# A change to a kernel

A Trainium2 kernel in raw Bass. Each change is traced through the code before it is run; then its result is given, and at the end why.

## The inputs

From the reference program:

~~~python
kernel_name = 'mk_gnn_preln_d2_gnn_r32_004d2e'
~~~

The reference program's inputs, by name, type and shape:

~~~text
x: float32 [3125, 64]
src: int32 [53125]
dst: int32 [53125]
edge_attr_32: float32 [53125, 32]
L0_gnn_w_q: float32 [64, 64]
L0_gnn_w_k: float32 [64, 64]
L0_gnn_w_v: float32 [64, 64]
L0_gnn_w_o: float32 [64, 64]
L0_gnn_ln1_g: float32 [64]
L0_gnn_ln1_b: float32 [64]
L0_gnn_ln2_g: float32 [64]
L0_gnn_ln2_b: float32 [64]
L0_gnn_ff1_w: float32 [64, 256]
L0_gnn_ff1_b: float32 [256]
L0_gnn_ff2_w: float32 [256, 64]
L0_gnn_ff2_b: float32 [64]
L1_gnn_We: float32 [64, 32]
L1_gnn_be: float32 [64]
L1_gnn_W1: float32 [64, 64]
L1_gnn_b1: float32 [64]
L1_gnn_W2: float32 [64, 64]
L1_gnn_b2: float32 [64]
~~~

## The kernel

This version passes the check below. Parts that the changes do not touch are left out, as marked.

~~~python
from contextlib import ExitStack
import concourse.bass as bass
from concourse import mybir
F32 = mybir.dt.float32
BF16 = mybir.dt.bfloat16
I32 = mybir.dt.int32
ALU = mybir.AluOpType
ACT = mybir.ActivationFunctionType
AX = mybir.AxisListType
ET = mybir.EngineType
N, D, H, FF, EC = 3125, 64, 4, 256, 32
E = 53125
HD = D // H
P = 128
NP, NT = 125, 25
TILES = -(-E // P)
G = 8
GROUPS = TILES // G
RING = 4
ROUNDS = GROUPS // RING
ACC_COLS = N + P
VD = D + H
EPS = 1e-5
DEN_EPS = 1e-16
assert TILES % G == 0 and GROUPS % RING == 0 and NP * NT == N
HALVES = [range(0, 13), range(13, NT)]
def blocks_of(size):
    return [(half, range(a, min(a + size, ts.stop))) for half, ts in enumerate(HALVES)
            for a in range(ts.start, ts.stop, size)]
TBLOCKS = blocks_of(4)
QBLOCKS = blocks_of(2)
OBLOCKS = blocks_of(8)
JOBS = {"xnT": TBLOCKS, "qkv": QBLOCKS, "den": blocks_of(NT), "recT": TBLOCKS, "attn": OBLOCKS, "xn2T": TBLOCKS,
        "ff1": [(half, ts, c) for half, ts in TBLOCKS for c in range(2)], "ff2": OBLOCKS,
        "h1T": TBLOCKS, "z1": TBLOCKS, "out": OBLOCKS}
ORDER = [("xnT", 0, "AV"), ("qkv", 0, "AV"), ("xnT", 1, "AV"), ("qkv", 1, "AV"),
# ... lines 37 to 40 left out
def number_jobs():
    table, n, emptied = {}, 0, {"A": 0, "V": 0}
    for name, half, engines in ORDER:
        for k in [k for k, job in enumerate(JOBS[name]) if job[0] == half]:
            engine = engines[k % len(engines)]
            emptied[engine] += 1
            table[name, k] = (n, emptied["A"], emptied["V"], engine)
            n += 1
    return table
NUMBERS = number_jobs()
BY_NUMBER = {v[0]: v for v in NUMBERS.values()}
def jobs_of(name, half, engine="AV"):
    return [(k, job[1:]) for k, job in enumerate(JOBS[name]) if job[0] == half and NUMBERS[name, k][3] in engine]
def last_of(name, half):
    return NUMBERS[name, jobs_of(name, half)[-1][0]]
PIECES = [HALVES[0], range(13, 19), range(19, NT)]
def build(nc, x, srcg, dstT, dstrow, eaT, wqkv, wo, ff1w, ff1b, ff2w, weT, w1T, w2T, cols, rows,
          q_table, kv_table, h_table, rel_table, out):
    with ExitStack() as ctx:
        def sb(name, shape, dt=F32):
            return ctx.enter_context(nc.sbuf_tensor(name, shape, dt))
        def psum(name, shape):
            return ctx.enter_context(nc.psum_tensor(name, shape, F32))
        def sem(name):
            return ctx.enter_context(nc.semaphore(name))
        iota_w = sb("iota_w", [P, P])
        iota_p = sb("iota_p", [P, 1])
        ident = sb("ident", [P, P])
        eps_col = sb("eps_col", [P, 1])
        zeros = sb("zeros", [P, D])
# ... lines 71 to 80 left out
        dstT_i = sb("dstT_i", [P, TILES], I32)
        base_i = sb("base_i", [P, TILES], I32)
        rel = sb("rel", [P, TILES])
        dst_rows = sb("dst_rows", [GROUPS, G, P], I32)
        rel_rows = sb("rel_rows", [GROUPS, G, P], BF16)
# ... lines 86 to 89 left out
        q_sb = sb("q_sb", [NP, NT, D])
        sq = q_sb
        rec_wide = cen
        kv_sb = sb("kv_sb", [NP, NT, 2 * D])
# ... lines 94 to 96 left out
        acc = sb("acc", [P, ACC_COLS])
# ... lines 98 to 114 left out
        ps_node = [psum(f"ps_node{b}", [P, 512]) for b in range(2)]
        banks = [t[:, :] for t in ps_node + ps_edge] + [t[:, a:a + 512] for t in ps_sum for a in (0, 512)]
        positions = ps_node[0][:, 0:P]
        weights = ps_node[1][:, 0:G * H]
        x_landed = [sem(f"x_landed{half}") for half in range(2)]
        weights_landed = sem("weights_landed")
        dst_landed = sem("dst_landed")
        dst_rows_landed = sem("dst_rows_landed")
        rel_stored = sem("rel_stored")
        rel_made = sem("rel_made")
        tables_stored = sem("tables_stored")
        h_stored = sem("h_stored")
        out_stored = sem("out_stored")
        idx_landed = [sem(f"idx_landed{b}") for b in range(RING)]
        kv_landed = [sem(f"kv_landed{b}") for b in range(RING)]
        qwin_landed = [sem(f"qwin_landed{b}") for b in range(RING)]
        drow_landed = [sem(f"drow_landed{b}") for b in range(RING)]
# ... lines 132 to 137 left out
        windows_made = sem("windows_made")
# ... lines 139 to 146 left out
        centred = sem("centred")
# ... lines 148 to 161 left out
        summed = sem("summed")
        added = sem("added")
# ... lines 164 to 167 left out
        summed1 = sem("summed1")
        added1 = sem("added1")
        def rounds(engine, body):
            body(0, True, False)
            with engine.Fori(1, ROUNDS - 1) as r:
                body(r, False, False)
            body(ROUNDS - 1, False, True)
        def by_nodes(engine, dst_rows, src_rows, signal, partitions=(0, 112, NP)):
            for a, b in zip(partitions, partitions[1:]):
                engine.dma_start(dst_rows[a:b], src_rows[a:b]).then_inc(signal, 16)
        def dram_nodes(table, ts):
            return table[0:N, :].rearrange("(p t) d -> p t d", t=NT)[:, ts.start:ts.stop, :]
        def sbuf_nodes(tensor, ts):
            return tensor[:, ts.start:ts.stop, :]
        def by_columns_of(tensor, ts):
            return tensor[0:D, 0:N].rearrange("d (p t) -> d t p", t=NT)[:, ts.start:ts.stop, :]
        def as_columns(bank, ts):
            return bank[0:D, 0:len(ts) * NP].rearrange("d (t p) -> d t p", p=NP)
        def halves_done(half):
            return half + 1
        block = ctx.enter_context(nc.Block())
        @block.sync
        def _(sp):
            for half, ts in enumerate(HALVES):
                by_nodes(sp, sbuf_nodes(x_sb, ts), dram_nodes(x, ts), x_landed[half])
            sp.dma_start(dst_rows[:, :, :], dstrow[:, :, :]).then_inc(dst_rows_landed, 16)
            sp.dma_start(dstT_i[:, :], dstT[:, :]).then_inc(dst_landed, 16)
            sp.dma_start(base_i[:, :], dstT[0:1, :].partition_broadcast(P)).then_inc(dst_landed, 16)
            for b in range(RING):
                sp.dma_start(idx[b][:, :], srcg[b]).then_inc(idx_landed[b], 16)
                sp.dma_start(ea[b][:, :, :], eaT[b]).then_inc(ea_landed[b], 16)
            sp.wait_ge(rel_made, 1)
            sp.dma_start(rel_table[:, :], rel_rows[:, :, :].rearrange("g j e -> g (j e)")).then_inc(rel_stored, 16)
            sp.wait_ge(rel_stored, 16)
            for b in range(RING):
                sp.dma_start(drow[b][:, :], rel_table[b:b + 1, :].partition_broadcast(P)).then_inc(drow_landed[b], 16)
            sp.wait_ge(consts_made, 1)
            sp.dma_start(q_table[N:N + P, :], zeros[:, :]).then_inc(tables_stored, 16)
            for ts in PIECES:
                last_job = max(k for k, (_, us) in enumerate(QBLOCKS) if us.start < ts.stop)
                _, n_act, n_dve, _ = NUMBERS["qkv", last_job]
                sp.wait_ge(emptied_act, n_act)
                sp.wait_ge(emptied_dve, n_dve)
                by_nodes(sp, dram_nodes(q_table, ts), sbuf_nodes(q_sb, ts), tables_stored)
                by_nodes(sp, dram_nodes(kv_table, ts), sbuf_nodes(kv_sb, ts), tables_stored)
            def load_windows(group, b, slot_free):
                _, bases = nc.values_load_multi_w_load_instructions(
                    base_i[0:1, bass.ds(group * G, G)], engines=[ET.SP], min_val=0, max_val=N - 1,
                    skip_runtime_bounds_check_because="dst is a node's number, the first of a tile never padding")
                slot_free()
                for j in range(G):
                    sp.dma_start(qwin[b][:, j, :], q_table[bass.ds(bases[j], P), :]).then_inc(qwin_landed[b], 16)
            sp.wait_ge(tables_stored, 16 * TABLE_DMAS)
            sp.wait_ge(dst_landed, 32)
            for b in range(RING):
                load_windows(b, b, lambda: None)
            def next_inputs(r, first, last):
                if last:
                    return
                for b in range(RING):
# ... lines 228 to 240 left out
            for half, ts in enumerate(HALVES):
                sp.wait_ge(normed, 2 * 3 + halves_done(half))
                by_nodes(sp, dram_nodes(h_table, ts), sbuf_nodes(h_sb, ts), h_stored)
            def next_inputs1(r, first, last):
                if last:
                    return
                for b in range(RING):
                    group = r * RING + b
                    sp.wait_ge(hg_landed[b], 16 * G * (r + 1))
                    sp.dma_start(idx[b][:, :], srcg[bass.ds(group + RING, 1)].rearrange("a p j -> (a p) j")
                                 ).then_inc(idx_landed[b], 16)
                    sp.wait_ge(emb_made, group + 1)
                    sp.dma_start(ea[b][:, :, :], eaT[bass.ds(group + RING, 1)].rearrange("a c j e -> (a c) j e")
                                 ).then_inc(ea_landed[b], 16)
            rounds(sp, next_inputs1)
            for k, (_, ts) in enumerate(OBLOCKS):
                sp.wait_ge(emptied_dve, NUMBERS["out", k][2])
                by_nodes(sp, dram_nodes(out, ts), sbuf_nodes(h_sb, ts), out_stored)
            sp.wait_ge(out_stored, 32 * len(OBLOCKS))
        @block.gpsimd
        def _(pool):
            nc.gpsimd.iota(iota_w[:, :], [[1, P]], base=0, channel_multiplier=0,
                           allow_small_or_imprecise_dtypes=True).then_inc(iotas_made, 1)
            nc.gpsimd.iota(iota_p[:, :], [[0, 1]], base=0, channel_multiplier=1,
                           allow_small_or_imprecise_dtypes=True).then_inc(iotas_made, 1)
            def load(dst, src):
                pool.dma_start(dst, src).then_inc(weights_landed, 16)
            load(cols_sb[:, :], cols[:, :])
            load(wqkv_sb[:, :], wqkv[:, :])
            load(wo_sb[:, :], wo[:, :])
            load(ff1w_sb[:, :], ff1w[:, :])
            load(ff1b_sb[:, :], ff1b[:, :])
            load(ff2w_sb[:, :, :], ff2w[:, :].rearrange("(c p) n -> p c n", p=P))
            load(rows_sb[:, :, :], rows[:, :, :].partition_broadcast(P))
            load(weT_sb[:, :], weT[:, :])
            load(w1T_sb[:, :], w1T[:, :])
            load(w2T_sb[:, :], w2T[:, :])
            pool.wait_ge(iotas_made, 2)
            nc.gpsimd.memset(acc[0:D, :], 0.0).then_inc(acc_cleared, 1)
            pool.wait_ge(acc_cleared, 1)
            nc.gpsimd.memset(acc[D:VD, :], DEN_EPS).then_inc(acc_cleared, 1)
            pool.wait_ge(acc_cleared, 2)
            pool.wait_ge(weights_landed, 16 * WEIGHT_DMAS)
            for half, ts in enumerate(HALVES):
                pool.wait_ge(centred, halves_done(half))
                nc.gpsimd.tensor_tensor(sbuf_nodes(x_sb, ts), sbuf_nodes(x_sb, ts),
                                        rows_sb[0:NP, 0:1, :].to_broadcast([NP, len(ts), D]),
                                        ALU.add).then_inc(x_biased, 1)
            def gather(r, b, table, width, landed):
                for j in range(G):
                    pool.indirect_dma_start(
                        out=kv[b][:, j, 0:width], out_offset=None, in_=table,
                        in_offset=bass.IndirectOffsetOnAxis(ap=idx[b][:, j:j + 1], axis=0)).then_inc(landed[b], 16)
            def gather_kv(r, first, last):
                for b in range(RING):
                    pool.wait_ge(idx_landed[b], 16 * (r + 1))
                    if not first:
                        pool.wait_ge(vals_made, (r - 1) * RING + b + 1)
                    pool.sem_inc(gathers_begun, 1)
                    gather(r, b, kv_table[:, :], 2 * D, kv_landed)
            pool.wait_ge(tables_stored, 16 * TABLE_DMAS)
            rounds(pool, gather_kv)
            def gather_h(r, first, last):
                for b in range(RING):
                    pool.wait_ge(idx_landed[b], 16 * (ROUNDS + r + 1))
                    if not first:
                        pool.wait_ge(message_made, (r - 1) * RING + b + 1)
                    pool.sem_inc(gathers_begun, 1)
                    gather(r, b, h_table[:, :], D, hg_landed)
            pool.wait_ge(x_biased, 2)
            for half, ts in enumerate(HALVES):
                pool.wait_ge(centred, 2 * 2 + halves_done(half))
                nc.gpsimd.tensor_tensor(sbuf_nodes(x1_sb, ts), sbuf_nodes(x1_sb, ts), sbuf_nodes(x_sb, ts),
                                        ALU.add).then_inc(residual_made, 1)
            pool.wait_ge(h_stored, 64)
            rounds(pool, gather_h)
        @block.tensor
        def _(pe):
            def emptied(job):
                _, n_act, n_dve, _ = job
                if n_act:
                    pe.wait_ge(emptied_act, n_act)
                if n_dve:
                    pe.wait_ge(emptied_dve, n_dve)
            def bank_of(name, k):
                n = NUMBERS[name, k][0]
                if n >= len(banks):
                    emptied(BY_NUMBER[n - len(banks)])
                return banks[n % len(banks)]
            def transposes(name, half, source, norm):
                pe.wait_ge(normed, 2 * norm + halves_done(half))
                for k, (ts,) in jobs_of(name, half):
                    bank = bank_of(name, k)
                    for i, t in enumerate(ts):
                        last = nc.tensor.transpose(bank[0:D, i * NP:(i + 1) * NP], source[:, t, :],
                                                   ident[0:NP, 0:NP])
                    last.then_inc(bank_filled, 1)
            def by_columns(name, half, source, weights_sb, width):
                for k, (ts,) in jobs_of(name, half):
                    bank = bank_of(name, k)
                    for i, t in enumerate(ts):
                        last = nc.tensor.matmul(bank[0:NP, i * width:(i + 1) * width],
                                                source[:, t * NP:(t + 1) * NP], weights_sb[:, :],
                                                start=True, stop=True)
                    last.then_inc(bank_filled, 1)
            pe.wait_ge(consts_made, 1)
            pe.wait_ge(weights_landed, 16 * WEIGHT_DMAS)
            for half in range(2):
                transposes("xnT", half, cen, 1)
                emptied(last_of("xnT", half))
                by_columns("qkv", half, xnT, wqkv_sb, 3 * D)
            def expand(r, b, first):
                group = r * RING + b
                pe.wait_ge(spread_made, group + 1)
                pe.wait_ge(qwin_landed[b], 16 * G * (r + 1))
                if not (first and b < 2):
                    pe.wait_ge(prod_made, group - 1)
                for j in range(G):
                    last = nc.tensor.matmul(ps_edge[b % 2][:, j * D:(j + 1) * D], spread[b % 2][:, j, :],
                                            qwin[b][:, j, :], start=True, stop=True)
                last.then_inc(spread_used, 1)
            def edges0(r, first, last_round):
                if first:
                    expand(0, 0, True)
                for b in range(RING):
# ... lines 366 to 368 left out
                    elif not last_round:
                        expand(r + 1, 0, False)
                    pe.wait_ge(vals_made, group + 1)
                    pe.wait_ge(weights_made, group + 1)
                    pe.wait_ge(collect_made, group + 1)
                    if not (first and b < 2):
                        pe.wait_ge(added, G * (group - 1))
                    for j in range(G):
                        last = nc.tensor.matmul(ps_sum[b % 2][0:VD, j * P:(j + 1) * P], vals[b % 2][:, j, :],
                                                collect[b % 2][:, j, :], start=True, stop=True)
                    last.then_inc(summed, 1)
            emptied(last_of("qkv", 1))
            rounds(pe, edges0)
            pe.wait_ge(added, G * GROUPS)
            for half in range(2):
                for k, (ts,) in jobs_of("den", half):
                    bank = bank_of("den", k)
                    for i, t in enumerate(ts):
                        last = nc.tensor.matmul(bank[0:NP, i * H:(i + 1) * H], acc[D:VD, t:N:NT],
                                                ident[D:VD, D:VD], start=True, stop=True)
                    last.then_inc(bank_filled, 1)
            for half in range(2):
                pe.wait_ge(rec_widened, halves_done(half))
                for k, (ts,) in jobs_of("recT", half):
                    bank = bank_of("recT", k)
                    for i, t in enumerate(ts):
                        last = nc.tensor.transpose(bank[0:D, i * NP:(i + 1) * NP],
                                                   rec_wide[:, t, :],
                                                   ident[0:NP, 0:NP])
                    last.then_inc(bank_filled, 1)
            for half in range(2):
                emptied(last_of("recT", half))
                by_columns("attn", half, mT, wo_sb, D)
            def ff1(half):
                for k, (ts, c) in jobs_of("ff1", half):
                    bank = bank_of("ff1", k)
                    emptied(NUMBERS["xn2T", k // 2])
                    nc.tensor.matmul(bank[:, 0:len(ts) * NP], ff1w_sb[:, c * P:(c + 1) * P],
                                     xnT[:, ts.start * NP:ts.stop * NP], start=True, stop=True
                                     ).then_inc(bank_filled, 1)
            def ff2(half):
                emptied(last_of("ff1", half))
                for k, (ts,) in jobs_of("ff2", half):
                    bank = bank_of("ff2", k)
                    for i, t in enumerate(ts):
                        for c in range(2):
                            last = nc.tensor.matmul(bank[0:NP, i * D:(i + 1) * D], ffT[:, c, t * NP:(t + 1) * NP],
                                                    ff2w_sb[:, c, :], start=(c == 0), stop=(c == 1))
                    last.then_inc(bank_filled, 1)
            transposes("xn2T", 0, cen, 2)
            ff1(0)
            transposes("xn2T", 1, cen, 2)
            ff2(0)
            ff1(1)
            ff2(1)
            for half in range(2):
                transposes("h1T", half, h_sb, 3)
            def embed(r, b, first):
                group = r * RING + b
                pe.wait_ge(ea_landed[b], 16 * (r + 1))
                if not (first and b < 2):
                    pe.wait_ge(message_made, group - 1)
                for j in range(G):
                    last = nc.tensor.matmul(ps_edge[b % 2][:, j * D:(j + 1) * D], ea[b][:, j, :],
                                            weT_sb[:, :], start=True, stop=True)
                last.then_inc(emb_made, 1)
            def edges1(r, first, last_round):
                if first:
                    embed(0, 0, True)
                for b in range(RING):
                    group = r * RING + b
                    if b + 1 < RING:
                        embed(r, b + 1, first)
                    elif not last_round:
                        embed(r + 1, 0, False)
                    pe.wait_ge(relu_made, group + 1)
                    pe.wait_ge(collect1_made, group + 1)
                    if not (first and b < 2):
                        pe.wait_ge(added1, G * (group - 1))
                    for j in range(G):
                        last = nc.tensor.matmul(ps_sum[b % 2][0:D, j * P:(j + 1) * P], vals[b % 2][:, j, 0:D],
                                                collect[b % 2][:, j, :], start=True, stop=True)
                    last.then_inc(summed1, 1)
            emptied(last_of("h1T", 1))
            rounds(pe, edges1)
            pe.wait_ge(added1, G * GROUPS)
            for half in range(2):
                for k, (ts,) in jobs_of("z1", half):
                    bank = bank_of("z1", k)
                    nc.tensor.matmul(bank[0:D, 0:len(ts) * NP], w1T_sb[:, :],
                                     by_columns_of(acc, ts), start=True, stop=True).then_inc(bank_filled, 1)
            for half in range(2):
                emptied(last_of("z1", half))
                by_columns("out", half, mT, w2T_sb, D)
        @block.scalar
        def _(act):
            def squares(n, half):
                ts = HALVES[half]
                act.wait_ge(centred, 2 * n + halves_done(half))
                nc.scalar.activation(sbuf_nodes(sq, ts), sbuf_nodes(cen, ts), ACT.Square).then_inc(squared, 1)
            def deviations(n, half):
                ts = HALVES[half]
                act.wait_ge(variance_ready, 2 * n + halves_done(half))
                nc.scalar.activation(stat[:, 3, ts.start:ts.stop], stat[:, 2, ts.start:ts.stop], ACT.Sqrt,
                                     bias=eps_col[0:NP, :], scale=1.0 / D).then_inc(deviation_ready, 1)
            def fetch_sqrt():
                nc.scalar.activation(set_scratch[:, :], eps_col[:, :], ACT.Sqrt)
            def filled(name, k):
                n = NUMBERS[name, k][0]
                act.wait_ge(bank_filled, n + 1)
                return banks[n % len(banks)]
            def scaled_transpose(name, k, ts, g, b):
                bank = filled(name, k)
                nc.scalar.activation(xnT[:, ts.start * NP:ts.stop * NP], bank[0:D, 0:len(ts) * NP],
                                     ACT.Identity, bias=cols_sb[:, b:b + 1], scale=cols_sb[:, g:g + 1]
                                     ).then_inc(emptied_act, 1)
            act.wait_ge(consts_made, 1)
            fetch_sqrt()
            squares(0, 0)
# ... lines 488 to 493 left out
            deviations(1, 1)
            act.wait_ge(weights_landed, 16 * WEIGHT_DMAS)
            for half in range(2):
                for k, (ts,) in jobs_of("xnT", half, "A"):
# ... lines 498 to 504 left out
            def make_spread(r, b, first):
                group = r * RING + b
                act.wait_ge(drow_landed[b], 16 * (r + 1))
                nc.scalar.activation(away[b % 2][:, :], drow[b][:, :], ACT.Abs,
                                     bias=minus_p[:, :]).then_inc(away_made, 1)
                if not (first and b < 2):
                    act.wait_ge(spread_used, group - 1)
                act.wait_ge(away_made, group + 1)
                nc.scalar.activation(spread[b % 2][:, :, :].rearrange("p j e -> p (j e)"), away[b % 2][:, :], ACT.Relu,
                                     bias=1.0, scale=-1.0).then_inc(spread_made, 1)
            def exps(r, first, last):
                if first:
                    make_spread(0, 0, True)
                for b in range(RING):
# ... lines 519 to 521 left out
                    elif not last:
                        make_spread(r + 1, 0, False)
                    act.wait_ge(alpha_made, group + 1)
                    if not (first and b == 0):
                        act.wait_ge(vals_made, group)
                    nc.scalar.activation(weights, alpha[b % 2][:, :], ACT.Exp).then_inc(exp_made, 1)
                    if not (first and b < 2):
                        act.wait_ge(summed, group - 1)
                    nc.scalar.activation(vals[b % 2][:, :, D:VD],
                                         alpha[b % 2][:, :].rearrange("p (j h) -> p j h", h=H),
                                         ACT.Exp).then_inc(weights_made, 1)
            act.wait_ge(emptied_act, last_of("qkv", 1)[1])
            act.wait_ge(emptied_dve, last_of("qkv", 1)[2])
            rounds(act, exps)
            def relu_of(k, ts, c):
                bank = filled("ff1", k)
                nc.scalar.activation(ffT[:, c, ts.start * NP:ts.stop * NP], bank[:, 0:len(ts) * NP], ACT.Relu,
                                     bias=ff1b_sb[:, c:c + 1]).then_inc(emptied_act, 1)
            fetch_sqrt()
            for half, ts in enumerate(HALVES):
                act.wait_ge(emptied_dve, last_of("den", half)[2])
                nc.scalar.activation(sbuf_nodes(rec_wide, ts).rearrange("p t (h c) -> p t h c", c=HD),
                                     sbuf_nodes(rec, ts).unsqueeze(3).to_broadcast([NP, len(ts), H, HD]),
# ... lines 545 to 569 left out
                                         ).then_inc(emptied_act, 1)
            def relus(r, first, last):
                for b in range(RING):
                    group = r * RING + b
                    act.wait_ge(message_made, group + 1)
                    if not (first and b < 2):
                        act.wait_ge(summed1, group - 1)
                    nc.scalar.activation(vals[b % 2][:, :, 0:D], prod[b % 2][:, :, :],
                                         ACT.Relu).then_inc(relu_made, 1)
            rounds(act, relus)
            for half in range(2):
                for k, (ts,) in jobs_of("z1", half, "A"):
                    bank = filled("z1", k)
# ... lines 583 to 585 left out
        def _(dve):
            done = [0]
            def link(ins):
                done[0] += 1
                ins.then_inc(dve_chain, 1)
                dve.wait_ge(dve_chain, done[0])
# ... lines 592 to 597 left out
            def over_features(column, ts):
                return stat[:, column, ts.start:ts.stop].unsqueeze(2).to_broadcast([NP, len(ts), D])
            def norm_centre(half, source):
                ts = HALVES[half]
                link(nc.vector.tensor_reduce(stat[:, 0, ts.start:ts.stop], sbuf_nodes(source, ts), AX.X, ALU.add))
                nc.vector.scalar_tensor_tensor(sbuf_nodes(cen, ts), over_features(0, ts), -1.0 / D,
                                               sbuf_nodes(source, ts), ALU.mult, ALU.add).then_inc(centred, 1)
            def norm_variance(n, half):
                ts = HALVES[half]
                dve.wait_ge(squared, 2 * n + halves_done(half))
                nc.vector.tensor_reduce(stat[:, 2, ts.start:ts.stop], sbuf_nodes(sq, ts), AX.X,
                                        ALU.add).then_inc(variance_ready, 1)
            def norm_scale(n, half, result, op0, scalar):
                ts = HALVES[half]
                dve.wait_ge(deviation_ready, 2 * n + halves_done(half))
                link(nc.vector.reciprocal(stat[:, 4, ts.start:ts.stop], stat[:, 3, ts.start:ts.stop]))
                nc.vector.scalar_tensor_tensor(sbuf_nodes(result, ts), sbuf_nodes(cen, ts), scalar,
                                               over_features(4, ts), op0, ALU.mult).then_inc(normed, 1)
            def filled(name, k):
                n = NUMBERS[name, k][0]
                dve.wait_ge(bank_filled, n + 1)
                return banks[n % len(banks)]
            dve.wait_ge(dst_rows_landed, 16)
            nc.vector.tensor_tensor(rel_rows[:, :, :], dst_rows[:, :, :],
                                    dst_rows[:, :, 0:1].to_broadcast([GROUPS, G, P]), ALU.subtract
                                    ).then_inc(rel_made, 1)
            dve.wait_ge(x_landed[0], 32)
            norm_centre(0, x_sb)
            dve.wait_ge(x_landed[1], 32)
            norm_centre(1, x_sb)
            norm_variance(0, 0)
            norm_variance(0, 1)
# ... lines 630 to 633 left out
            norm_variance(1, 0)
            dve.wait_ge(normed, 2)
            norm_centre(1, h_sb)
            norm_scale(1, 0, cen, ALU.mult, 1.0)
            norm_variance(1, 1)
            norm_scale(1, 1, cen, ALU.mult, 1.0)
            dve.wait_ge(dst_landed, 32)
            nc.vector.tensor_tensor(rel[:, :], dstT_i[:, :], base_i[:, :], ALU.subtract).then_inc(windows_made, 1)
            dve.wait_ge(weights_landed, 16 * WEIGHT_DMAS)
            def scaled_transposes(name, half, g, b):
                for k, (ts,) in jobs_of(name, half, "V"):
                    bank = filled(name, k)
                    nc.vector.tensor_scalar(xnT[:, ts.start * NP:ts.stop * NP], bank[0:D, 0:len(ts) * NP],
                                            cols_sb[:, g:g + 1], cols_sb[:, b:b + 1], ALU.mult, ALU.add
                                            ).then_inc(emptied_dve, 1)
            for half in range(2):
                scaled_transposes("xnT", half, 0, 1)
                for k, (ts,) in jobs_of("qkv", half, "V"):
                    bank = filled("qkv", k)
                    view = bank[0:NP, 0:len(ts) * 3 * D].rearrange("p (t c) -> p t c", c=3 * D)
                    nc.vector.tensor_scalar(sbuf_nodes(q_sb, ts), view[:, :, 0:D], HD ** -0.5, None, ALU.mult)
                    nc.vector.tensor_copy(sbuf_nodes(kv_sb, ts), view[:, :, D:3 * D]).then_inc(emptied_dve, 1)
            dve.wait_ge(emptied_act, last_of("qkv", 1)[1])
            dve.wait_ge(emptied_dve, last_of("qkv", 1)[2])
            dve.wait_ge(windows_made, 1)
            link(nc.vector.tensor_copy(positions, iota_w[:, :]))
            def make_collect(r, b, first, used, made):
                group = r * RING + b
                if not (first and b < 2):
                    dve.wait_ge(used, group - 1)
                nc.vector.tensor_tensor(collect[b % 2][:, :, :],
                                        positions.unsqueeze(1).to_broadcast([P, G, P]),
                                        rel[:, bass.ds(group * G, G)].unsqueeze(2).to_broadcast([P, G, P]),
                                        ALU.is_equal).then_inc(made, 1)
            def add_windows(group, b, rows, was_summed, was_added, none_before):
                _, bases = nc.values_load_multi_w_load_instructions(
                    base_i[0:1, bass.ds(group * G, G)], engines=[ET.DVE], min_val=0, max_val=N - 1,
                    skip_runtime_bounds_check_because="dst is a node's number, the first of a tile never padding")
                dve.wait_ge(was_summed, group + 1)
                for j in range(G):
                    if not (none_before and j == 0):
                        dve.wait_ge(was_added, group * G + j)
                    window = acc[0:rows, bass.ds(bases[j], P)]
                    nc.vector.tensor_tensor(window, window, ps_sum[b % 2][0:rows, j * P:(j + 1) * P],
                                            ALU.add).then_inc(was_added, 1)
            def edges0(r, first, last_round):
                for b in range(RING):
# ... lines 681 to 687 left out
                    dve.wait_ge(prod_made, group + 1)
                    if not (first and b < 2):
                        dve.wait_ge(weights_made, group - 1)
                    nc.vector.tensor_reduce(alpha[b % 2][:, :],
                                            prod[b % 2][:, :, :].rearrange("p j (h c) -> p (j h) c", c=HD),
                                            AX.X, ALU.add).then_inc(alpha_made, 1)
                    last_group = last_round and b == RING - 1
                    if not (first and b == 0 or last_group):
                        add_windows(group - 1, (b - 1) % 2, VD, summed, added, first and b == 1)
                    dve.wait_ge(exp_made, group + 1)
                    if not (first and b < 2):
                        dve.wait_ge(summed, group - 1)
                    nc.vector.tensor_tensor(vals[b % 2][:, :, 0:D].rearrange("p j (h c) -> p j h c", c=HD),
                                            kv[b][:, :, D:2 * D].rearrange("p j (h c) -> p j h c", c=HD),
                                            weights.rearrange("p (j h) -> p j h", h=H).unsqueeze(3)
                                            .to_broadcast([P, G, H, HD]),
                                            ALU.mult).then_inc(vals_made, 1)
                    if last_group:
                        add_windows(group - 1, (b - 1) % 2, VD, summed, added, False)
            dve.wait_ge(acc_cleared, 2)
            rounds(dve, edges0)
            add_windows(GROUPS - 1, (RING - 1) % 2, VD, summed, added, False)
            for half in range(2):
                for k, (ts,) in jobs_of("den", half, "V"):
                    bank = filled("den", k)
                    nc.vector.reciprocal(sbuf_nodes(rec, ts),
                                         bank[0:NP, 0:len(ts) * H].rearrange("p (t h) -> p t h", h=H)
                                         ).then_inc(emptied_dve, 1)
            dve.wait_ge(added, G * GROUPS)
            for half in range(2):
                for k, (ts,) in jobs_of("recT", half, "V"):
# ... lines 719 to 722 left out
            def add_banks(name, half, result, other):
                for k, (ts,) in jobs_of(name, half, "V"):
                    bank = filled(name, k)
                    nc.vector.tensor_tensor(sbuf_nodes(result, ts),
                                            bank[0:NP, 0:len(ts) * D].rearrange("p (t d) -> p t d", d=D),
                                            sbuf_nodes(other, ts), ALU.add).then_inc(emptied_dve, 1)
            def relus_of(half):
                for k, (ts, c) in jobs_of("ff1", half, "V"):
                    bank = filled("ff1", k)
                    nc.vector.tensor_scalar(ffT[:, c, ts.start * NP:ts.stop * NP], bank[:, 0:len(ts) * NP],
                                            ff1b_sb[:, c:c + 1], 0.0, ALU.add, ALU.max).then_inc(emptied_dve, 1)
# ... lines 734 to 758 left out
            for half in range(2):
                for k, (ts,) in jobs_of("h1T", half, "V"):
                    bank = filled("h1T", k)
                    nc.vector.tensor_copy(by_columns_of(acc, ts), as_columns(bank, ts)).then_inc(emptied_dve, 1)
            dve.wait_ge(centred, 8)
            nc.vector.tensor_tensor(x_sb[:, :, :], x_sb[:, :, :], rows_sb[0:NP, 1:2, :].to_broadcast([NP, NT, D]),
                                    ALU.add).then_inc(b2_added, 1)
            dve.wait_ge(emptied_act, last_of("h1T", 1)[1])
            dve.wait_ge(emptied_dve, last_of("h1T", 1)[2])
            link(nc.vector.tensor_copy(positions, iota_w[:, :]))
            def edges1(r, first, last_round):
                for b in range(RING):
                    group = r * RING + b
# ... lines 772 to 783 left out
            for half in range(2):
                for k, (ts,) in jobs_of("z1", half, "V"):
                    bank = filled("z1", k)
                    nc.vector.tensor_scalar(mT[:, ts.start * NP:ts.stop * NP], bank[0:D, 0:len(ts) * NP],
                                            cols_sb[:, 4:5], 0.0, ALU.add, ALU.max).then_inc(emptied_dve, 1)
            dve.wait_ge(b2_added, 1)
            for half in range(2):
                add_banks("out", half, h_sb, x_sb)
WEIGHT_DMAS = 10
TABLE_DMAS = 1 + 4 * len(PIECES)
def kernel(**inputs):
    import numpy as _np
    import concourse.bacc as _bacc
    from concourse import mybir as _mybir
    from concourse.bass_utils import run_bass_kernel_spmd as _run
    a = {k: _np.asarray(v) for k, v in inputs.items()}
    edges = TILES * P
    def padded(v, fill):
        return _np.concatenate([v, _np.full((edges - E,) + v.shape[1:], fill, v.dtype)])
    src, dst = padded(a["src"], 0), padded(a["dst"], -1)
    edge_attr = padded(a["edge_attr_32"], 0)
    wqkv = _np.concatenate([a["L0_gnn_w_q"], a["L0_gnn_w_k"], a["L0_gnn_w_v"]], axis=1)
    laid = {
        "x": a["x"],
        "srcg": src.reshape(GROUPS, G, P).transpose(0, 2, 1),
        "dstT": dst.reshape(TILES, P).T,
        "dstrow": dst.reshape(GROUPS, G, P),
        "eaT": _np.concatenate([edge_attr.reshape(GROUPS, G, P, EC).transpose(0, 3, 1, 2),
                                _np.ones((GROUPS, 1, G, P), edge_attr.dtype)], axis=1),
        "wqkv": wqkv,
        "wo": a["L0_gnn_w_o"],
        "ff1w": a["L0_gnn_ff1_w"], "ff1b": a["L0_gnn_ff1_b"].reshape(2, P).T, "ff2w": a["L0_gnn_ff2_w"],
        "weT": _np.concatenate([a["L1_gnn_We"].T, a["L1_gnn_be"][None]]),
        "w1T": a["L1_gnn_W1"].T, "w2T": a["L1_gnn_W2"].T,
        "cols": _np.stack([a["L0_gnn_ln1_g"], a["L0_gnn_ln1_b"], a["L0_gnn_ln2_g"], a["L0_gnn_ln2_b"],
                           a["L1_gnn_b1"]], axis=1),
        "rows": _np.stack([a["L0_gnn_ff2_b"], a["L1_gnn_b2"]])[None],
    }
    nc = _bacc.Bacc("TRN2", target_bir_lowering=False, num_devices=1)
    arrays, args = {}, []
    for name, v in laid.items():
        v = _np.ascontiguousarray(v)
        arrays[f"in_{name}"] = v
        args.append(nc.dram_tensor(f"in_{name}", v.shape, _mybir.dt.from_np(v.dtype), kind="ExternalInput").ap())
    f32 = _mybir.dt.float32
    tables = [nc.dram_tensor("q_table", (ACC_COLS, D), f32, kind="Internal").ap(),
              nc.dram_tensor("kv_table", (N, 2 * D), f32, kind="Internal").ap(),
              nc.dram_tensor("h_table", (N, D), f32, kind="Internal").ap(),
              nc.dram_tensor("rel_table", (GROUPS, G * P), _mybir.dt.bfloat16, kind="Internal").ap()]
    out = nc.dram_tensor("out_0", (N, D), f32, kind="ExternalOutput").ap()
    build(nc, *args, *tables, out)
    r = _run(nc, [arrays], core_ids=[0])
    return r.results[0]["out_0"]
~~~

## The check

Each version is built for the chip and then run in the instruction-level simulator with its race detector on. The run must end, and the outputs must be finite and agree with the reference within bounds. A version can fail by a data race, a semaphore race, a deadlock, NaN or inf, wrong values, a read of memory that it has not written, or a refusal by the build. The simulator fills memory that was never written with NaN and refuses most reads of bytes that still belong to an earlier tile.

## Change 1, to the kernel above

~~~diff
--- before.py
+++ after.py
@@ -16,12 +16,15 @@
 TILES = -(-E // P)
 G = 8
 GROUPS = TILES // G
+PART = 2
+PARTS = G // PART
 RING = 4
 ROUNDS = GROUPS // RING
 ACC_COLS = N + P
 VD = D + H
 EPS = 1e-5
 DEN_EPS = 1e-16
+WARM = (4, 3, 2, 3, 0)
 assert TILES % G == 0 and GROUPS % RING == 0 and NP * NT == N
 HALVES = [range(0, 13), range(13, NT)]
 def blocks_of(size):
@@ -122,7 +125,8 @@
         dst_rows_landed = sem("dst_rows_landed")
         rel_stored = sem("rel_stored")
         rel_made = sem("rel_made")
-        tables_stored = sem("tables_stored")
+        kv_stored = sem("kv_stored")
+        q_stored = sem("q_stored")
         h_stored = sem("h_stored")
         out_stored = sem("out_stored")
         idx_landed = [sem(f"idx_landed{b}") for b in range(RING)]
@@ -202,14 +206,14 @@
             for b in range(RING):
                 sp.dma_start(drow[b][:, :], rel_table[b:b + 1, :].partition_broadcast(P)).then_inc(drow_landed[b], 16)
             sp.wait_ge(consts_made, 1)
-            sp.dma_start(q_table[N:N + P, :], zeros[:, :]).then_inc(tables_stored, 16)
+            sp.dma_start(q_table[N:N + P, :], zeros[:, :]).then_inc(q_stored, 16)
             for ts in PIECES:
                 last_job = max(k for k, (_, us) in enumerate(QBLOCKS) if us.start < ts.stop)
                 _, n_act, n_dve, _ = NUMBERS["qkv", last_job]
                 sp.wait_ge(emptied_act, n_act)
                 sp.wait_ge(emptied_dve, n_dve)
-                by_nodes(sp, dram_nodes(q_table, ts), sbuf_nodes(q_sb, ts), tables_stored)
-                by_nodes(sp, dram_nodes(kv_table, ts), sbuf_nodes(kv_sb, ts), tables_stored)
+                by_nodes(sp, dram_nodes(kv_table, ts), sbuf_nodes(kv_sb, ts), kv_stored)
+                by_nodes(sp, dram_nodes(q_table, ts), sbuf_nodes(q_sb, ts), q_stored)
             def load_windows(group, b, slot_free):
                 _, bases = nc.values_load_multi_w_load_instructions(
                     base_i[0:1, bass.ds(group * G, G)], engines=[ET.SP], min_val=0, max_val=N - 1,
@@ -217,7 +221,7 @@
                 slot_free()
                 for j in range(G):
                     sp.dma_start(qwin[b][:, j, :], q_table[bass.ds(bases[j], P), :]).then_inc(qwin_landed[b], 16)
-            sp.wait_ge(tables_stored, 16 * TABLE_DMAS)
+            sp.wait_ge(q_stored, 16 * (1 + 2 * len(PIECES)))
             sp.wait_ge(dst_landed, 32)
             for b in range(RING):
                 load_windows(b, b, lambda: None)
@@ -298,7 +302,7 @@
                         pool.wait_ge(vals_made, (r - 1) * RING + b + 1)
                     pool.sem_inc(gathers_begun, 1)
                     gather(r, b, kv_table[:, :], 2 * D, kv_landed)
-            pool.wait_ge(tables_stored, 16 * TABLE_DMAS)
+            pool.wait_ge(kv_stored, 16 * 2 * len(PIECES))
             rounds(pool, gather_kv)
             def gather_h(r, first, last):
                 for b in range(RING):
@@ -316,6 +320,10 @@
             rounds(pool, gather_h)
         @block.tensor
         def _(pe):
+            def keep_warm(products):
+                for _ in range(products):
+                    nc.tensor.matmul(ps_node[1][:, :], ident[:, :],
+                                     iota_w[:, :].unsqueeze(1).to_broadcast([P, 4, P]), start=True, stop=True)
             def emptied(job):
                 _, n_act, n_dve, _ = job
                 if n_act:
@@ -345,6 +353,8 @@
                     last.then_inc(bank_filled, 1)
             pe.wait_ge(consts_made, 1)
             pe.wait_ge(weights_landed, 16 * WEIGHT_DMAS)
+            pe.wait_ge(centred, 3)
+            keep_warm(WARM[0])
             for half in range(2):
                 transposes("xnT", half, cen, 1)
                 emptied(last_of("xnT", half))
@@ -376,16 +386,18 @@
                     for j in range(G):
                         last = nc.tensor.matmul(ps_sum[b % 2][0:VD, j * P:(j + 1) * P], vals[b % 2][:, j, :],
                                                 collect[b % 2][:, j, :], start=True, stop=True)
-                    last.then_inc(summed, 1)
+                        if j % PART == PART - 1:
+                            last.then_inc(summed, 1)
             emptied(last_of("qkv", 1))
             rounds(pe, edges0)
+            keep_warm(WARM[1])
             pe.wait_ge(added, G * GROUPS)
             for half in range(2):
                 for k, (ts,) in jobs_of("den", half):
                     bank = bank_of("den", k)
                     for i, t in enumerate(ts):
-                        last = nc.tensor.matmul(bank[0:NP, i * H:(i + 1) * H], acc[D:VD, t:N:NT],
-                                                ident[D:VD, D:VD], start=True, stop=True)
+                        last = nc.tensor.transpose(bank[0:NP, i * H:(i + 1) * H], acc[D:VD, t:N:NT],
+                                                   ident[D:VD, D:VD])
                     last.then_inc(bank_filled, 1)
             for half in range(2):
                 pe.wait_ge(rec_widened, halves_done(half))
@@ -415,6 +427,7 @@
                             last = nc.tensor.matmul(bank[0:NP, i * D:(i + 1) * D], ffT[:, c, t * NP:(t + 1) * NP],
                                                     ff2w_sb[:, c, :], start=(c == 0), stop=(c == 1))
                     last.then_inc(bank_filled, 1)
+            keep_warm(WARM[4])
             transposes("xn2T", 0, cen, 2)
             ff1(0)
             transposes("xn2T", 1, cen, 2)
@@ -441,6 +454,8 @@
                         embed(r, b + 1, first)
                     elif not last_round:
                         embed(r + 1, 0, False)
+                    if last_round and b == RING - 1:
+                        keep_warm(WARM[2])
                     pe.wait_ge(relu_made, group + 1)
                     pe.wait_ge(collect1_made, group + 1)
                     if not (first and b < 2):
@@ -448,9 +463,11 @@
                     for j in range(G):
                         last = nc.tensor.matmul(ps_sum[b % 2][0:D, j * P:(j + 1) * P], vals[b % 2][:, j, 0:D],
                                                 collect[b % 2][:, j, :], start=True, stop=True)
-                    last.then_inc(summed1, 1)
+                        if j % PART == PART - 1:
+                            last.then_inc(summed1, 1)
             emptied(last_of("h1T", 1))
             rounds(pe, edges1)
+            keep_warm(WARM[3])
             pe.wait_ge(added1, G * GROUPS)
             for half in range(2):
                 for k, (ts,) in jobs_of("z1", half):
@@ -526,7 +543,7 @@
                         act.wait_ge(vals_made, group)
                     nc.scalar.activation(weights, alpha[b % 2][:, :], ACT.Exp).then_inc(exp_made, 1)
                     if not (first and b < 2):
-                        act.wait_ge(summed, group - 1)
+                        act.wait_ge(summed, PARTS * (group - 1))
                     nc.scalar.activation(vals[b % 2][:, :, D:VD],
                                          alpha[b % 2][:, :].rearrange("p (j h) -> p j h", h=H),
                                          ACT.Exp).then_inc(weights_made, 1)
@@ -573,7 +590,7 @@
                     group = r * RING + b
                     act.wait_ge(message_made, group + 1)
                     if not (first and b < 2):
-                        act.wait_ge(summed1, group - 1)
+                        act.wait_ge(summed1, PARTS * (group - 1))
                     nc.scalar.activation(vals[b % 2][:, :, 0:D], prod[b % 2][:, :, :],
                                          ACT.Relu).then_inc(relu_made, 1)
             rounds(act, relus)
@@ -617,10 +634,6 @@
                 n = NUMBERS[name, k][0]
                 dve.wait_ge(bank_filled, n + 1)
                 return banks[n % len(banks)]
-            dve.wait_ge(dst_rows_landed, 16)
-            nc.vector.tensor_tensor(rel_rows[:, :, :], dst_rows[:, :, :],
-                                    dst_rows[:, :, 0:1].to_broadcast([GROUPS, G, P]), ALU.subtract
-                                    ).then_inc(rel_made, 1)
             dve.wait_ge(x_landed[0], 32)
             norm_centre(0, x_sb)
             dve.wait_ge(x_landed[1], 32)
@@ -637,8 +650,6 @@
             norm_scale(1, 0, cen, ALU.mult, 1.0)
             norm_variance(1, 1)
             norm_scale(1, 1, cen, ALU.mult, 1.0)
-            dve.wait_ge(dst_landed, 32)
-            nc.vector.tensor_tensor(rel[:, :], dstT_i[:, :], base_i[:, :], ALU.subtract).then_inc(windows_made, 1)
             dve.wait_ge(weights_landed, 16 * WEIGHT_DMAS)
             def scaled_transposes(name, half, g, b):
                 for k, (ts,) in jobs_of(name, half, "V"):
@@ -648,11 +659,18 @@
                                             ).then_inc(emptied_dve, 1)
             for half in range(2):
                 scaled_transposes("xnT", half, 0, 1)
+                if half == 0:
+                    dve.wait_ge(dst_rows_landed, 16)
+                    nc.vector.tensor_tensor(rel_rows[:, :, :], dst_rows[:, :, :],
+                                            dst_rows[:, :, 0:1].to_broadcast([GROUPS, G, P]), ALU.subtract
+                                            ).then_inc(rel_made, 1)
                 for k, (ts,) in jobs_of("qkv", half, "V"):
                     bank = filled("qkv", k)
                     view = bank[0:NP, 0:len(ts) * 3 * D].rearrange("p (t c) -> p t c", c=3 * D)
                     nc.vector.tensor_scalar(sbuf_nodes(q_sb, ts), view[:, :, 0:D], HD ** -0.5, None, ALU.mult)
                     nc.vector.tensor_copy(sbuf_nodes(kv_sb, ts), view[:, :, D:3 * D]).then_inc(emptied_dve, 1)
+            dve.wait_ge(dst_landed, 32)
+            nc.vector.tensor_tensor(rel[:, :], dstT_i[:, :], base_i[:, :], ALU.subtract).then_inc(windows_made, 1)
             dve.wait_ge(emptied_act, last_of("qkv", 1)[1])
             dve.wait_ge(emptied_dve, last_of("qkv", 1)[2])
             dve.wait_ge(windows_made, 1)
@@ -660,7 +678,7 @@
             def make_collect(r, b, first, used, made):
                 group = r * RING + b
                 if not (first and b < 2):
-                    dve.wait_ge(used, group - 1)
+                    dve.wait_ge(used, PARTS * (group - 1))
                 nc.vector.tensor_tensor(collect[b % 2][:, :, :],
                                         positions.unsqueeze(1).to_broadcast([P, G, P]),
                                         rel[:, bass.ds(group * G, G)].unsqueeze(2).to_broadcast([P, G, P]),
@@ -669,8 +687,9 @@
                 _, bases = nc.values_load_multi_w_load_instructions(
                     base_i[0:1, bass.ds(group * G, G)], engines=[ET.DVE], min_val=0, max_val=N - 1,
                     skip_runtime_bounds_check_because="dst is a node's number, the first of a tile never padding")
-                dve.wait_ge(was_summed, group + 1)
                 for j in range(G):
+                    if j % PART == 0:
+                        dve.wait_ge(was_summed, PARTS * group + j // PART + 1)
                     if not (none_before and j == 0):
                         dve.wait_ge(was_added, group * G + j)
                     window = acc[0:rows, bass.ds(bases[j], P)]
@@ -691,19 +710,16 @@
                     nc.vector.tensor_reduce(alpha[b % 2][:, :],
                                             prod[b % 2][:, :, :].rearrange("p j (h c) -> p (j h) c", c=HD),
                                             AX.X, ALU.add).then_inc(alpha_made, 1)
-                    last_group = last_round and b == RING - 1
-                    if not (first and b == 0 or last_group):
-                        add_windows(group - 1, (b - 1) % 2, VD, summed, added, first and b == 1)
                     dve.wait_ge(exp_made, group + 1)
                     if not (first and b < 2):
-                        dve.wait_ge(summed, group - 1)
+                        dve.wait_ge(summed, PARTS * (group - 1))
                     nc.vector.tensor_tensor(vals[b % 2][:, :, 0:D].rearrange("p j (h c) -> p j h c", c=HD),
                                             kv[b][:, :, D:2 * D].rearrange("p j (h c) -> p j h c", c=HD),
                                             weights.rearrange("p (j h) -> p j h", h=H).unsqueeze(3)
                                             .to_broadcast([P, G, H, HD]),
                                             ALU.mult).then_inc(vals_made, 1)
-                    if last_group:
-                        add_windows(group - 1, (b - 1) % 2, VD, summed, added, False)
+                    if not (first and b == 0):
+                        add_windows(group - 1, (b - 1) % 2, VD, summed, added, first and b == 1)
             dve.wait_ge(acc_cleared, 2)
             rounds(dve, edges0)
             add_windows(GROUPS - 1, (RING - 1) % 2, VD, summed, added, False)
@@ -790,7 +806,6 @@
             for half in range(2):
                 add_banks("out", half, h_sb, x_sb)
 WEIGHT_DMAS = 10
-TABLE_DMAS = 1 + 4 * len(PIECES)
 def kernel(**inputs):
     import numpy as _np
     import concourse.bacc as _bacc
~~~

### Trace

1. The hunks in order.
   - Constants `PART = 2`, `PARTS = 4`, `WARM = (4, 3, 2, 3, 0)`.
   - `tables_stored` is split into `kv_stored` and `q_stored`. The store order within a piece is swapped, the SP and Pool waits are changed, and `TABLE_DMAS` goes.
   - `keep_warm` on PE writes all of `ps_node[1]` from `ident` and `iota_w`. It is called in five places, with an added wait `centred >= 3`.
   - `summed` and `summed1` rise at j = 1, 3, 5, 7 of a group. Waits on them are scaled by `PARTS` in ACT, `make_collect`, the `vals` product and `add_windows`.
   - The "den" matmul becomes a transpose.
   - `rel_rows` and `rel` are computed later on DVE.
   - `add_windows(group - 1)` moves behind the `vals` product.
   - Parts of `edges0`, `edges1`, `exps` and `next_inputs` are left out.

2. Do the split table counts match? `by_nodes` issues two DMAs, (0,112) and (112,125). `PIECES` has three entries. `q_stored` gets 1 + 6 = 7 DMAs, 112, and SP waits for `16 * (1 + 2 * 3)` = 112. `kv_stored` gets 6, 96, and Pool waits for 96. Both are full totals, so no partial count of mixed DMAs is trusted.

   Pool no longer waits for the q stores. `q_sb` is also `sq`, overwritten by later squares on ACT. ACT reaches those after `exps`, whose `alpha_made` follows the products from `expand`. `expand` waits `qwin_landed`, issued by SP after `q_stored` reached 112. That chain closes the reuse.

3. Is `keep_warm` legal, and is bank 1 free each time? The operands are fp32 SBUF. The moving view `[P, 4, P]` is 512 columns and the output is 512 fp32, one 2 KiB bank. `ident` follows `consts_made`, waited for by PE. How that signal follows the iotas is in lines left out.
   - WARM[0], four products: no job has used bank 1 yet, and PE writes later jobs after them. `centred` reaches 3 on DVE from norm work needing ACT and loads, with no PE result visible in the chain.
   - WARM[1], three: `weights` is `ps_node[1][:, 0:32]`. PE's last trip waited `vals_made >= GROUPS`, raised by the DVE product that reads `weights`, itself after `exp_made`. Both users are finished.
   - WARM[2], two, and WARM[3], three: `emptied(last_of("h1T", 1))` covers the cumulative counts of all earlier jobs. `positions` lives in bank 0. No printed layer-1 line uses bank 1 there.
   - WARM[4] is zero products.

   The Trainium skill's tensor page says matmuls start and complete in program order, so later PE jobs overwrite these products.

4. Does the den transpose keep shape and value? The input `acc[64:68, t:N:25]` is [4, 125], `ident[64:68, 64:68]` is [4, 4] and the output is [125, 4]. The data remains the first operand and the identity the second, as in the former product. Both operands start at partition 64, and input and output are fp32. The result is the same denominators.

5. Do the moved subtractions starve a consumer? SP stops at `rel_made >= 1`. DVE raises it after `scaled_transposes("xnT", 0, ...)`, which needs PE, `normed` and Pool's weight loads; `x_landed` and `dst_rows_landed` were issued by SP before that stop. No cycle forms. `rel` is written before `dve.wait_ge(windows_made, 1)`, and `base_i` is read in `add_windows` only after `dst_landed >= 32`. Both close.

6. Does the later `add_windows` deadlock? Take group 5. DVE issues the `vals` product of 5, then adds group 4. PE sums of 4 need `vals_made >= 5`, already raised, and `added >= 8 * 3` = 24, reached when group 2 was added in trip 3. PE issues `expand(5)` before those sums; it needs `prod_made >= 4`, behind DVE already. Trip 0 adds nothing, trip 1 adds group 0 with `none_before`, and the last group is added after the rounds. The order is live.

7. Do the scaled counts protect slot reuse? For group g the guard is `summed >= 4 * (g - 1)`, meaning groups 0 to g - 2 are wholly summed. At g = 2 it is 4, group 0 complete; at g = 5 it is 16, groups 0 to 3. `collect` and `vals` have two slots, so this is exact. In `add_windows`, j = 0, 2, 4, 6 wait for 4g + 1 through 4g + 4. Each increment sits on the matmul at j = 1, 3, 5 or 7, so the bytes read are complete.

8. Bytes are settled, but are banks? `banks` slices `ps_sum` at 0 and 512, so each slot is two banks: j = 0..3 occupy columns 0..511, the first bank, and j = 4..7 the second. A part of two windows is 256 columns, half a bank.

   For group 0, PE finishes j = 1 and `summed` becomes 1. DVE passes `PARTS * 0 + 0 + 1` = 1 and reads `ps_sum[0][0:68, 0:128]`. PE still has j = 2 and 3, writing columns 256..511 of that bank on the same partitions. PE's only guard, `added >= G * (group - 1)`, was met before j = 0. Nothing holds PE until DVE finishes, nor DVE until j = 3. The same recurs at 4g + 3, with j = 4, 5 read against j = 6, 7 written.

9. Can the surrounding order close it? In middle trips PE may be done before DVE reaches the adds, but that is timing. For the final layer-0 group, DVE first adds the previous one, also only timing. The `was_added` waits order DVE with itself alone.

   The Trainium skill's PSUM page says a TensorE write and a VectorE access on one bank and 32-partition quadrant collide even at disjoint columns, and that guarding must be by bank, not by address. Here partitions 0..67 are shared. Previously the single increment after j = 7 excluded this; the new increments at j = 1 and j = 5 do not.

10. The table split, warm products, transpose, moved subtractions and counters hold in the printed lines. The remaining fault is the unordered pair in step 8: DVE reading half a PSUM bank while PE may write the other half. The values would be right byte for byte, so wrong values or NaN are not expected first. The forecast is a race report by PSUM bank conflict; the doubt is whether the detector sees an overlap with disjoint columns.

Verdict before the run: it fails with a data race (chance of passing: 36 in 100).

### Result

The version failed with a data race.

~~~text
PsumBankConflict: PSUM bank conflict (core 0): DVE READ(ps_sum0) and the earlier PE WRITE(ps_sum0) both use PSUM bank 2, partitions 0-31, and nothing orders them: the earlier instruction is PE instruction #74 and engine DVE is only synchronized with PE instructions through #72.
Prior Instruction I-1854 :  PE Matmult out=[dt.float32@ps_sum0_set+384:[[1024, 68], [1, 128]]] in=[dt.float32@collect0_set+384:[[1024, 128], [1, 128]], dt.float32@vals0_set+204:[[544, 128], [1, 68]]] start_tensor_calc=True stop_tensor_calc=True tile_size=(128, 128) tile_position=(0, 0)  update:S[summed]++1
Current Instruction I-3273 : DVE TensorTensor out=[dt.float32@acc_set:R[DVE_tmp_3276][[3253, 68], [1, 128]]] in=[dt.float32@acc_set:R[DVE_tmp_3276][[3253, 68], [1, 128]], dt.float32@ps_sum0_set:[[1024, 68], [1, 128]]] op=AluOpType.add  update:S[added]++1
~~~

## Trying a fix

Step 8 found it: PE #74 writes `ps_sum0` at +384, window j = 3. DVE reads window 0 in bank 2, synchronized only through #72, which is j = 1. Let a part be one whole bank: 512 / 128 = 4 windows, in both layers.

~~~diff
--- before.py
+++ after.py
@@ -17,5 +17,5 @@
 G = 8
 GROUPS = TILES // G
-PART = 2
+PART = 4
 PARTS = G // PART
 RING = 4
~~~

Increments now follow j = 3 and j = 7, the last write into each bank, and DVE waits for 2g + 1 and 2g + 2. The scaled guards become 2(g - 1), still whole groups, and `added` protects slot reuse. DVE can overlap PE only in the other bank. The risk is a second fault hidden so far: a warm product on `ps_node[1]`, or left-out lines. Those printed look ordered, so a pass is likely. Chance of passing: 87 in 100.

The patched version passed the check.

The run confirms that the reported conflict is gone and that nothing hidden behind it fails; the patched version was not run on a chip. The patch cures the fault and gives up only signals inside a bank, two parts per group instead of four. "DVE can overlap PE only in the other bank" holds within one `ps_sum` slot: PE may also write the other slot's two banks. The warm products had no test alone.

## Why change 1 failed

The deciding rule is the Trainium skill's PSUM page: guard by bank and quadrant, not by address; the message applies the same rule. Before the change, `summed` and `summed1` rose once per group, after j = 7, when both banks of the slot were written.

A chip would be harmed if the two accesses overlap in time: the page measures `PSUM_COLLISION` and wrong read data even for disjoint columns.

The trace in hindsight. Steps 8 and 9 decided it. One detail of step 8 is false, without effect on the verdict: for group 0 PE does not wait on `added >= G * (group - 1)` at all, since `if not (first and b < 2)` skips it. In step 10, "The values would be right byte for byte" is false for a chip on which the two accesses collide: the columns read are finished, but the colliding read can return wrong data. The result settles the doubt in step 10: the detector does report disjoint columns of one bank. The later pair that step 8 named, j = 4 and 5 read against j = 6 and 7 written, has the same cause and is absent with `PART = 4`; it was not run separately. Step 3 rested in part on left-out lines, for `consts_made`, the `centred` chain and layer 1's use of bank 1; the patched version keeps those products and passes.

To carry over. When a completion signal for a group of matmuls is split into parts, check that no later matmul can write the PSUM bank and quadrant that the released reader touches, unless something else orders the two. A reader of finished columns can still collide with a TensorE write elsewhere in the same bank and quadrant. Where the outputs lie side by side on the same partitions, as here, ending each part on a bank boundary is enough within the group.
